# A change to a kernel

A Trainium2 kernel in raw Bass. Each change is traced through the code before it is run; then its result is given, and at the end why.

## The inputs

From the reference program:

~~~python
kernel_name = 'mk_decoder_preln_d2_seqx_r4_ab9c46'
~~~

The reference program's inputs, by name, type and shape:

~~~text
x: float32 [2, 1024, 256]
ctx_1024: float32 [2, 64, 256]
mask_SxS2_ik0: int32 [1024, 64]
L0_attn_W_in: float32 [512, 256]
L0_attn_W_dt: float32 [16, 256]
L0_attn_b_dt: float32 [16]
L0_attn_W_B: float32 [1024, 256]
L0_attn_W_C: float32 [1024, 256]
L0_attn_W_out: float32 [256, 256]
L0_attn_A_log: float32 [16]
L0_xattn_Wq: float32 [256, 256]
L0_xattn_bq: float32 [256]
L0_xattn_Wk: float32 [256, 256]
L0_xattn_bk: float32 [256]
L0_xattn_Wv: float32 [256, 256]
L0_xattn_bv: float32 [256]
L0_xattn_Wo: float32 [256, 256]
L0_xattn_bo: float32 [256]
L0_ffn_kernel: bfloat16 [256, 256]
L0_ffn_input_scale: float32 [1]
L0_ffn_kernel_scale: float32 [1]
L0_ffn_bias: bfloat16 [256]
L1_attn_Wq: float32 [256, 1024]
L1_attn_Wkv: float32 [256, 2048]
L1_attn_Wout: float32 [1024, 256]
L1_attn_b_out: float32 [256]
L1_attn_pos_emb: float32 [64, 64]
L1_xattn_w_q: float32 [256, 1024]
L1_xattn_w_k: float32 [256, 1024]
L1_xattn_w_v: float32 [256, 1024]
L1_xattn_out_w: float32 [256, 1024]
L1_xattn_out_b: float32 [256]
L1_ffn_w1: float32 [8, 256, 704]
L1_ffn_w3: float32 [8, 256, 704]
L1_ffn_w2: float32 [8, 704, 256]
~~~

## The kernel

This version passes the check below. Parts that the changes do not touch are left out, as marked.

~~~python
from contextlib import ExitStack
import numpy as np
import concourse.bass as bass
from concourse import mybir
ALU = mybir.AluOpType
ACT = mybir.ActivationFunctionType
AX = mybir.AxisListType
F32 = mybir.dt.float32
BF16 = mybir.dt.bfloat16
I32 = mybir.dt.int32
I16 = mybir.dt.int16
P = 128
B = 2
S = 1024
D = 256
H = 16
# ... lines 17 to 19 left out
HP = D // H
SC = 64
DH = 64
INNER = H * DH
PAIRS = H // 2
# ... lines 25 to 27 left out
KNOTS = 64
WB = 256
BLOCKS = S // WB
UT = 4
LEVELS = 6
MAGIC = 1.5 * 2.0 ** 23
# ... lines 34 to 38 left out
def make_signals(nc, ctx, stage, names):
    return {name: ctx.enter_context(nc.semaphore(f"{stage}_{name}")) for name in names.split()}
# ... lines 41 to 44 left out
class Chain:
    def __init__(self, engine, sem):
        self.engine, self.sem, self.count = engine, sem, 0
    def __call__(self, instruction):
        self.count += 1
        instruction.then_inc(self.sem, 1)
        self.engine.wait_ge(self.sem, self.count)
    def tick(self, instruction):
        self.count += 1
        instruction.then_inc(self.sem, 1)
    def sync(self):
        self.engine.wait_ge(self.sem, self.count)
# ... lines 57 to 66 left out
def psum_banks(ctx, nc, stage):
    return ctx.enter_context(nc.psum_tensor(f"banks_{stage}", [P, 8, 512], F32))
def spread(ap, *dims):
    return ap.broadcast_to(list(dims))
def norm_vector(nc, dve, link, sig, call, x, h, work):
# ... lines 72 to 78 left out
    nc.vector.tensor_scalar(veps[:], mv[:, :, 1], LN_EPS, None, ALU.add).then_inc(sig["norm_var"], 1)
    dve.wait_ge(sig["norm_rstd"], call + 1)
    for lane in range(B):
        nc.vector.tensor_scalar(h[:, lane, :], x[:, lane, :], mv[:, lane, 0:1], rstd[:, lane:lane + 1],
                                ALU.subtract, ALU.mult).then_inc(sig["norm_h"], 1)
# ... lines 84 to 96 left out
def project_tensor(nc, pe, lhs_of, w, chunks, bank, bias=None, ones=None):
# ... lines 98 to 105 left out
def softmax_vector(nc, dve, link, sig, lane, scores, probs, top, total, inv, bias=None):
# ... lines 107 to 112 left out
    nc.vector.tensor_tensor(probs[:, lane, :, :], raw, spread(top[:, lane, :, None], P, H, SC),
                            ALU.subtract).then_inc(sig["scores_shifted"], 1)
# ... lines 115 to 128 left out
def build_constants(nc, a, keep):
    with ExitStack() as ctx:
        def sb(name, shape, dt=F32):
            return ctx.enter_context(nc.sbuf_tensor(f"c_{name}", shape, dt))
        sig = make_signals(nc, ctx, "c", "loaded pool dve masks ctx_turned ctx_t k0 v0 k1 v1 a_exp k0_t v1_out")
        bank = psum_banks(ctx, nc, "c")
# ... lines 135 to 173 left out
        def _(pool):
# ... lines 175 to 186 left out
            link.tick(nc.gpsimd.affine_select(out=keep["upper_neg"][:], in_=keep["upper_neg"][:],
                                              compare_op=ALU.is_ge, fill=NEVER, base=0, pattern=[[1, P]],
                                              channel_multiplier=-1))
            link.tick(nc.gpsimd.affine_select(out=block_mask[:], in_=block_mask[:], compare_op=ALU.is_ge, fill=0.0,
                                              base=0, pattern=[[-HP, 8]], channel_multiplier=1))
            link.sync()
            nc.gpsimd.affine_select(out=block_mask[:], in_=block_mask[:], compare_op=ALU.is_ge, fill=0.0,
                                    base=HP - 1, pattern=[[HP, 8]], channel_multiplier=-1).then_inc(sig["masks"], 1)
        @block.tensor
        def _(pe):
            pe.wait_ge(sig["loaded"], 16 * loads)
            pe.wait_ge(sig["masks"], 1)
# ... lines 199 to 213 left out
                last = nc.tensor.matmul(bank[:, 2, b * D:(b + 1) * D], keep["ones"][0:1, :], bv[0:1, :],
                                        start=False, stop=True)
# ... lines 216 to 234 left out
        def _(act):
# ... lines 236 to 238 left out
            for m in range(KC):
                nc.scalar.activation(k_t[:, m, :], bank[:, 1, m * P:(m + 1) * P], ACT.Identity,
                                     bias=bk[:, m:m + 1]).then_inc(sig["k0_t"], 1)
        @block.vector
        def _(dve):
# ... lines 244 to 250 left out
            turned = bank[:, 0, 0:KC * P].rearrange("p (k b s) -> p k b s", k=KC, b=B)
            nc.vector.tensor_copy(ctx_t[:], turned).then_inc(sig["ctx_t"], 1)
            for r in range(2):
                nc.vector.tensor_copy(ctx_tt[:, :, :, r, :], turned).then_inc(sig["ctx_t"], 1)
# ... lines 255 to 263 left out
            dve.wait_ge(sig["masks"], 1)
# ... lines 265 to 292 left out
def build_layer0(nc, a, keep, scratch):
    with ExitStack() as ctx:
        def sb(name, shape, dt=F32):
            return ctx.enter_context(nc.sbuf_tensor(f"l0_{name}", shape, dt))
        meet = {"arrived": ctx.enter_context(nc.semaphore("l0_meet_arrived")),
                "cleared": ctx.enter_context(nc.semaphore("l0_meet_cleared")),
                "left": ctx.enter_context(nc.semaphore("l0_meet_left"))}
        weights_loaded = ctx.enter_context(nc.semaphore("l0_weights_loaded"))
        bank = psum_banks(ctx, nc, "l0")
# ... lines 302 to 319 left out
        gate = sb("gate", [P, B, D])
# ... lines 321 to 335 left out
        probs_t = sb("probs_t", [P, B, PAIRS, P])
        top = sb("top", [P, B, H])
        total = sb("total", [P, B, H])
        inv = sb("inv", [P, B, H])
# ... lines 340 to 351 left out
        ident, ones, state = keep["ident"], keep["ones"], keep["state"]
        sig = make_signals(
            nc, ctx, "l0",
            "x_loaded dve act norm_var norm_rstd norm_h norm_turned norm_ht xzdt bt bt_out ct ct_out "
            "xz_out xz_gate brows brows_out dt_abs dt_ln decay cum cum_out esums xd rows rows_out lmat gmat mmat "
            "ssd y y_turned y_t out out_q q0 scores scores_shifted probs probs_turned probs_t av "
            "hq hq_turned hq_t ffn h_rev q1 q1_out k1 k1_out v1 v1_out x_out stored")
# ... lines 359 to 396 left out
        def _(pe):
# ... lines 398 to 413 left out
            with pe.Fori(0, TILES) as c:
# ... lines 415 to 436 left out
                nc.tensor.matmul(bank[:, 3, 0:B * H], keep["upper"][:], flat, start=True, stop=True)
                nc.tensor.matmul(bank[:, 3, B * H:2 * B * H], ones[:], flat, start=True, stop=True).then_inc(sig["cum"], 1)
# ... lines 439 to 506 left out
                for lane in range(B):
                    pe.wait_ge(sig["probs_t"], lane + 1)
# ... lines 509 to 517 left out
                project_tensor(nc, pe, lambda k, lane: y_t[:, k, lane, :], wo0, KC, bank[:, 1, :], bo, ones).then_inc(
# ... lines 519 to 541 left out
        def _(act):
            link = Chain(act, sig["act"])
            def turned(call):
                act.wait_ge(sig["norm_turned"], call + 1)
                nc.scalar.copy(h_t[:], bank[:, 0, :].rearrange("p (k b t) -> p k b t", k=KC, b=B)).then_inc(
                    sig["norm_ht"], 1)
            def y_turned(call):
                act.wait_ge(sig["y_turned"], call + 1)
                nc.scalar.copy(y_t[:], bank[:, 0, :].rearrange("p (k b t) -> p k b t", k=KC, b=B)).then_inc(
# ... lines 551 to 555 left out
            with act.Fori(0, TILES) as c:
                link.count = 0
                turned(NORM_MAMBA)
                act.wait_ge(sig["xzdt"], 1)
                for lane in range(B):
                    nc.scalar.copy(xz[:, lane, :], bank[:, 1 + lane, :]).then_inc(sig["xz_out"], 1)
                act.wait_ge(sig["dt_abs"], 1)
                link(nc.scalar.activation(dt_abs[:], dt_abs[:], ACT.Exp, scale=-1.0))
                nc.scalar.activation(dt_abs[:], dt_abs[:], ACT.Ln, bias=1.0).then_inc(sig["dt_ln"], 1)
                for half in range(2):
                    act.wait_ge(sig["bt"], half + 1)
                    nc.scalar.copy(half_of(b_t, half), pair_of_banks(4 + 2 * half)).then_inc(sig["bt_out"], 1)
                act.wait_ge(sig["xz_out"], B)
                nc.scalar.activation(gate[:], xz[:, :, D:2 * D], ACT.Exp, scale=-1.0).then_inc(sig["xz_gate"], 1)
                act.wait_ge(sig["brows"], 1)
                nc.scalar.copy(b_rows[:, 0, :], pair_of_banks(1)).then_inc(sig["brows_out"], 1)
                act.wait_ge(sig["brows"], 2)
                nc.scalar.copy(b_rows[:, 1, :], pair_of_banks(4)).then_inc(sig["brows_out"], 1)
# ... lines 574 to 579 left out
                turned(NORM_CROSS)
                act.wait_ge(sig["out_q"], 1)
                for m in range(KC):
                    nc.scalar.activation(q0[:, m, :, :].rearrange("p b t -> p (b t)"),
                                         bank[:, 1, m * 256:(m + 1) * 256], ACT.Identity,
                                         bias=bq[:, m:m + 1]).then_inc(sig["q0"], 1)
# ... lines 586 to 588 left out
                for lane in range(B):
                    act.wait_ge(sig["probs_turned"], lane + 1)
                    nc.scalar.copy(probs_t[:, lane].rearrange("p m t -> p (m t)"),
                                   pair_of_banks(4 + 2 * lane)).then_inc(sig["probs_t"], 1)
                y_turned(1)
                act.wait_ge(sig["hq_turned"], 1)
                nc.scalar.copy(hq_t[:].rearrange("p k b t -> p (k b t)"), bank[:, 0, 0:256].bitcast(BF16)).then_inc(
                    sig["hq_t"], 1)
                turned(TURN_SELF)
                nc.scalar.copy(h_rev[:, :, :, ::-1],
                               bank[:, 0, :].rearrange("p (k b t) -> p k b t", k=KC, b=B)).then_inc(sig["h_rev"], 1)
                for half in range(2):
                    act.wait_ge(sig["q1"], half + 1)
                    nc.scalar.mul(half_of(q1, half), pair_of_banks(4 + 2 * half), DH ** -0.5).then_inc(sig["q1_out"], 1)
                act.wait_ge(sig["v1"], 1)
                nc.scalar.copy(v1[:, 0, :], pair_of_banks(4)).then_inc(sig["v1_out"], 1)
                act.wait_ge(sig["v1"], 2)
                nc.scalar.copy(v1[:, 1, :], pair_of_banks(6)).then_inc(sig["v1_out"], 1)
                end_of_pass(act, "scalar", c, meet)
        @block.vector
        def _(dve):
# ... lines 610 to 612 left out
            def add_to_x(call):
                dve.wait_ge(sig["out"], call + 1)
                link(nc.vector.tensor_tensor(x[:], x[:], bank[:, 1, :].rearrange("p (b d) -> p b d", b=B), ALU.add))
            with dve.Fori(0, TILES) as c:
                link.count = 0
# ... lines 618 to 620 left out
                link(nc.vector.tensor_tensor(dt_raw[:], bank[:, 3, 0:B * H].rearrange("p (b h) -> p b h", b=B),
                                             spread(keep["b_dt"][:, None, :], P, B, H), ALU.add))
                nc.vector.scalar_tensor_tensor(dt_abs[:], dt_raw[:], -1.0, dt_raw[:], ALU.mult, ALU.max).then_inc(sig["dt_abs"], 1)
                dve.wait_ge(sig["dt_ln"], 1)
                link(nc.vector.scalar_tensor_tensor(dt[:], dt_raw[:], 0.0, dt_abs[:], ALU.max, ALU.add))
                nc.vector.tensor_tensor(decay[:], dt[:], spread(keep["a_neg"][:, None, :], P, B, H),
                                        ALU.mult).then_inc(sig["decay"], 1)
                dve.wait_ge(sig["xz_out"], B)
                link(nc.vector.tensor_tensor(xs[:].rearrange("p b (h c) -> p b h c", h=H),
                                             xz[:, :, 0:D].rearrange("p b (h c) -> p b h c", h=H),
                                             spread(dt[:, :, :, None], P, B, H, HP), ALU.mult))
# ... lines 632 to 639 left out
                nc.vector.tensor_tensor(sums[:, 2], sums[:, 1], sums[:, 0], ALU.subtract).then_inc(sig["cum_out"], 1)
                for lane in range(B):
                    dve.wait_ge(sig["rows"], lane + 1)
                    for r in range(2):
                        for m in range(PAIRS):
                            last = nc.vector.scalar_tensor_tensor(
# ... lines 646 to 648 left out
                                ALU.subtract, ALU.min)
                    last.then_inc(sig["rows_out"], 1)
                dve.wait_ge(sig["esums"], 1)
                nc.vector.tensor_tensor(xd[:].rearrange("p b (h c) -> p b h c", h=H),
                                        xs[:].rearrange("p b (h c) -> p b h c", h=H),
                                        spread(esums[:, 2, :, :, None], P, B, H, HP), ALU.mult).then_inc(sig["xd"], 1)
                dve.wait_ge(sig["xz_gate"], 1)
                link(nc.vector.tensor_scalar(gate[:], gate[:], 1.0, None, ALU.add))
                link(nc.vector.reciprocal(gate[:], gate[:]))
                link(nc.vector.tensor_tensor(gate[:], gate[:], xz[:, :, D:2 * D], ALU.mult))
                for lane in range(B):
# ... lines 660 to 662 left out
                    nc.vector.tensor_tensor(lmat[:, lane].rearrange("p r m t -> p (r m t)"),
                                            lmat[:, lane].rearrange("p r m t -> p (r m t)"),
                                            bank[:, at:at + 4, :].rearrange("p n c -> p (n c)"),
                                            ALU.mult).then_inc(sig["mmat"], 1)
# ... lines 667 to 669 left out
                for r in range(2):
                    link(nc.vector.tensor_tensor(
                        y5[:, :, :, r, :], bank[:, 5 + r, 0:D].rearrange("p (b m c) -> p b m c", b=B, m=PAIRS),
                        spread(e5[:, 0, :, :, r, None], P, B, PAIRS, HP), ALU.mult))
                link(nc.vector.tensor_tensor(y[:], y[:], bank[:, 4, :].rearrange("p (b d) -> p b d", b=B), ALU.add))
                nc.vector.tensor_tensor(y[:], y[:], gate[:], ALU.mult).then_inc(sig["y"], 1)
                inc = bank[:, 7, :].rearrange("p (b m r c) -> p b m r c", b=B, m=PAIRS, r=2)
                for r in range(2):
                    half = slice(r * 64, r * 64 + 64)
                    link(nc.vector.tensor_tensor(state[half], state[half],
                                                 spread(e5[half, 1, :, :, r, None], 64, B, PAIRS, HP), ALU.mult))
                for r in range(2):
                    half = slice(r * 64, r * 64 + 64)
                    link(nc.vector.tensor_tensor(state[half], state[half], inc[half, :, :, r, :], ALU.add))
                add_to_x(0)
                norm_vector(nc, dve, link, sig, NORM_CROSS, x, h, norm_work)
                for lane in range(B):
                    softmax_vector(nc, dve, link, sig, lane,
                                   pair_of_banks(4 + 2 * lane).rearrange("p (h s) -> p h s", h=H), probs, top,
                                   total, inv)
                for lane in range(B):
                    softmax_total(nc, dve, link, sig, lane, probs, total, inv)
                dve.wait_ge(sig["av"], 1)
                nc.vector.tensor_tensor(y[:].rearrange("p b (h c) -> p b h c", h=H),
                                        bank[:, 1, :].rearrange("p (b h c) -> p b h c", b=B, h=H),
                                        spread(inv[:, :, :, None], P, B, H, HP), ALU.mult).then_inc(sig["y"], 1)
# ... lines 696 to 698 left out
                link(nc.vector.tensor_scalar(v8[:], h_bf[:].rearrange("p b d -> p (b d)"), keep["inv_s_in"][:, 0:1],
                                             None, ALU.mult))
# ... lines 701 to 703 left out
                link(nc.vector.tensor_scalar(y_bf[:], bank[:, 1, :].rearrange("p (b d) -> p b d", b=B),
                                             keep["s_out"][:, 0:1], None, ALU.mult))
                link(nc.vector.tensor_tensor(y_bf2[:], y_bf[:], spread(keep["ffn_bias"][:, None, :], P, B, D), ALU.add))
                nc.vector.tensor_tensor(x[:], x[:], y_bf2[:], ALU.add).then_inc(sig["x_out"], 1)
# ... lines 708 to 714 left out
SLOTS = 4
CAP = KNOTS - 1.5
def build_attention(nc, a, keep, scratch):
    with ExitStack() as ctx:
        def sb(name, shape, dt=F32):
            return ctx.enter_context(nc.sbuf_tensor(f"at_{name}", shape, dt))
        meet = {"arrived": ctx.enter_context(nc.semaphore("at_meet_arrived")),
                "cleared": ctx.enter_context(nc.semaphore("at_meet_cleared")),
                "left": ctx.enter_context(nc.semaphore("at_meet_left"))}
        ready = ctx.enter_context(nc.semaphore("at_ready"))
        bank = psum_banks(ctx, nc, "at")
        q = sb("q", [DH, SLOTS, S])
        k = sb("k", [DH, SLOTS, S])
        v = sb("v", [P, SLOTS, TILES, DH])
# ... lines 729 to 743 stand in the diff
        flags = sb("flags", [1, BLOCKS], I32)
        tanhs = sb("tanhs", [P, UT, WB])
        gates = sb("gates", [P, UT, WB])
        posn = sb("posn", [P, UT, WB])
# ... lines 748 to 757 stand in the diff
        cope = sb("cope", [P, 2, UT, S])
# ... lines 759 to 776 stand in the diff
        def stored(n):
            return sig["stored_odd"] if n % 2 else sig["stored_even"]
        def while_low(eng, n, g, blk, body, counts):
            eng.wait_ge(sig["flag"], g * (BLOCKS - 1) + blk)
            flag = eng.value_load(flags[0:1, blk:blk + 1])
            with eng.If(flag > 0):
                body(n, g, blk)
                if blk + 1 < BLOCKS:
                    while_low(eng, n, g, blk + 1, body, counts)
            with eng.Else():
                for name, added in counts(blk):
                    if added:
                        eng.sem_inc(sig[name], added)
        block = ctx.enter_context(nc.Block())
        @block.sync
        def _(sp):
            sp.dma_start(pos[:], a["L1_attn_pos_emb"]).then_inc(ready, 16)
            def load(slot, head):
                for src, dst in ((scratch["q"], q), (scratch["k"], k)):
                    sp.dma_start(dst[:, slot, :], src.rearrange("b (h d) t -> d (b h) t", d=DH)[
# ... lines 797 to 802 left out
            with sp.Fori(0, passes) as i:
                for n in range(count):
                    sp.wait_ge(sig["out"], n + 1)
                    slot, u = units[n]
                    sp.dma_start(
                        scratch["o"][bass.ds(i * SLOTS + slot, 1), u * UT * P:(u + 1) * UT * P, :].rearrange(
                            "o (t p) d -> p (o t) d", p=P), out[:, n % 2]).then_inc(stored(n), 16)
                    if u == TILES // UT - 1:
                        load(slot, ((i + 1) % passes) * SLOTS + slot)
                for n in (0, 1):
                    sp.wait_ge(stored(n), 16 * (count // 2))
                end_of_pass(sp, "sync", i + 1, meet)
            for slot in range(SLOTS):
                sp.wait_ge(slot_loaded[slot], 48 * (passes + 1))
        @block.gpsimd
# ... lines 818 to 832 stand in the diff
                    pe.wait_ge(sig["table_out"], g)
                for t in range(UT):
                    at = (u * UT + t) * P
                    last = nc.tensor.matmul(bank[:, 7, t * KNOTS:(t + 1) * KNOTS], q[:, slot, at:at + P], pos[:],
                                            start=True, stop=True)
                last.then_inc(sig["table"], 1)
            def gate_scores(n, g, blk):
                slot, u = units[n]
                if g or blk:
                    pe.wait_ge(sig["gate"], g * BLOCKS + blk)
                for t in range(UT):
                    at = (u * UT + t) * P
                    last = nc.tensor.matmul(bank[:, t // 2, (t % 2) * WB:(t % 2 + 1) * WB], q[:, slot, at:at + P],
                                            k[:, slot, blk * WB:(blk + 1) * WB], start=True, stop=True)
                last.then_inc(sig["gate_sim"], 1)
            def count_low(g, blk):
                pe.wait_ge(sig["low"], g * (BLOCKS - 1) + blk + 1)
                nc.tensor.matmul(bank[0:1, 7, 0:UT], ones[:, 0:1], low[:], start=True, stop=True).then_inc(
                    sig["counted"], 1)
            def next_block(n, g, blk):
                gate_scores(n, g, blk)
                if blk + 1 < BLOCKS:
                    count_low(g, blk)
            def more_blocks(n, g):
                while_low(pe, n, g, 1, next_block,
                          lambda blk: (("gate_sim", BLOCKS - blk), ("counted", BLOCKS - 1 - blk)))
            def attend(n, t):
                slot, u = units[n]
                at = (u * UT + t) * P
                done = n * UT + t
                if done:
                    pe.wait_ge(sig["logits"], done)
                for m in range(2):
                    last = nc.tensor.matmul(bank[:, 2 + m, :], q[:, slot, at:at + P],
                                            k[:, slot, m * 512:(m + 1) * 512], start=True, stop=True)
                last.then_inc(sig["sim"], 1)
            def turn_and_apply(n, t):
                slot, u = units[n]
                done = n * UT + t
                pe.wait_ge(sig["exp"], done + 1)
                if done:
                    pe.wait_ge(sig["turned_out"], done)
                for m in range(TILES):
                    last = nc.tensor.transpose(bank[:, 4 + m // 4, (m % 4) * P:(m % 4 + 1) * P],
                                               logits[:, done % 2, m * P:(m + 1) * P], ident[:])
                last.then_inc(sig["turned"], 1)
                pe.wait_ge(sig["turned_out"], done + 1)
                if t == 0 and n:
                    pe.wait_ge(sig["out"], n)
                for m in range(TILES):
                    last = nc.tensor.matmul(bank[:, 6, t * DH:(t + 1) * DH], probs_t[:, done % 2, m * P:(m + 1) * P],
                                            v[:, slot, m, :], start=(m == 0), stop=(m == TILES - 1))
                if t == UT - 1:
                    last.then_inc(sig["av"], 1)
            def begin(i, n, g):
                slot, u = units[n]
                if u == 0:
                    pe.wait_ge(slot_loaded[slot], (i + (2 if n == count else 1)) * 48)
                make_table(n, g)
                gate_scores(n, g, 0)
            pe.wait_ge(slot_loaded[0], 48)
            make_table(0, 0)
            gate_scores(0, 0, 0)
            count_low(0, 0)
            more_blocks(0, 0)
            end_of_pass(pe, "tensor", 0, meet)
            with pe.Fori(0, passes) as i:
                begin(i, 1, 0)
                for n in range(count):
# ... lines 902 to 908 left out
                    if n + 1 < count:
                        begin(i, n + 2, n + 1)
                end_of_pass(pe, "tensor", i + 1, meet)
        @block.scalar
        def _(act):
            def gate(n, g, blk):
                done = g * BLOCKS + blk
                act.wait_ge(sig["gate_sim"], done + 1)
                nc.scalar.activation(tanhs[:].rearrange("p t n -> p (t n)"),
                                     bank[:, 0:2, :].rearrange("p n c -> p (n c)"), ACT.Tanh,
                                     scale=0.5).then_inc(sig["act"], 1)
                act.wait_ge(sig["act"], done + 1)
                if done:
                    act.wait_ge(sig["gate_used"], done)
                nc.scalar.activation(gates[:], tanhs[:], ACT.Copy, scale=0.5, bias=0.5).then_inc(sig["gate"], 1)
            def fill(n, g):
# ... lines 925 to 937 stand in the diff
                nc.scalar.copy(probs_t[:, done % 2, :], bank[:, 4:6, :].rearrange("p n c -> p (n c)")).then_inc(
# ... lines 939 to 944 stand in the diff
                gate(1, 0, 0)
                for n in range(count):
                    for t in range(UT):
# ... lines 948 to 953 stand in the diff
                        gate(n + 2, n + 1, 0)
# ... lines 955 to 961 stand in the diff
                    link.tick(make(t))
                link.sync()
            def load_table(g):
                dve.wait_ge(sig["table"], g + 1)
                if g:
                    dve.wait_ge(sig["filled"], g)
# ... lines 968 to 980 stand in the diff
                        posn[:, t, :], gates[:, t, :], caps[:], carry[:, t:t + 1] if blk else -0.5, ALU.add, ALU.min)
                    if t < UT - 1:
                        link.tick(scan)
                scan.then_inc(sig["gate_used"], 1)
                dve.wait_ge(sig["gate_used"], g * BLOCKS + blk + 1)
                link.sync()
# ... lines 987 to 1060 stand in the diff
                    counts.append(link.count)
                    encode(n, g, blk)
                def skipped(blk):
                    return (("dve", link.count - counts[blk - 1]), ("gate_used", BLOCKS - blk),
                            ("low", BLOCKS - 1 - blk), ("flag", BLOCKS - 1 - blk))
                while_low(dve, n, g, 1, body, skipped)
            def logits_of(n, t):
                done = n * UT + t
                dve.wait_ge(sig["sim"], done + 1)
                if t == 0 and n:
                    dve.wait_ge(sig["filled"], n)
                if done >= 2:
                    dve.wait_ge(sig["turned"], done - 1)
# ... lines 1074 to 1089 stand in the diff
            end_of_pass(dve, "vector", 0, meet)
            with dve.Fori(0, passes) as i:
# ... lines 1092 to 1100 stand in the diff
        def sb(name, shape, dt=F32):
            return ctx.enter_context(nc.sbuf_tensor(f"l1_{name}", shape, dt))
        meet = {"arrived": ctx.enter_context(nc.semaphore("l1_meet_arrived")),
                "cleared": ctx.enter_context(nc.semaphore("l1_meet_cleared")),
                "left": ctx.enter_context(nc.semaphore("l1_meet_left"))}
        weights_loaded = ctx.enter_context(nc.semaphore("l1_weights_loaded"))
        bank = psum_banks(ctx, nc, "l1")
        w_out = sb("w_out", [P, PAIRS, D])
        wq = sb("wq", [P, KC, INNER])
        wo = sb("wo", [P, PAIRS, D])
        b_out = sb("b_out", [1, D])
        bo = sb("bo", [1, D])
        weight_loads = 5
        x = sb("x", [P, B, D])
        o = sb("o", [P, B, INNER])
# ... lines 1116 to 1123 left out
        probs_t = sb("probs_t", [P, B, PAIRS, P])
        top = sb("top", [P, B, H])
        total = sb("total", [P, B, H])
        inv = sb("inv", [P, B, H])
# ... lines 1128 to 1131 left out
        ident, ones = keep["ident"], keep["ones"]
        sig = make_signals(
            nc, ctx, "l1",
            "rows_loaded expert_loaded dve norm_var norm_rstd norm_h norm_turned norm_ht o_turned o_t out q "
            "q_out scores scores_shifted probs probs_turned probs_t av o gate up expgate hidden ffn x_out "
# ... lines 1137 to 1175 left out
        def _(pe):
# ... lines 1177 to 1183 left out
            with pe.Fori(0, TILES) as c:
# ... lines 1185 to 1187 left out
                project_tensor(nc, pe, lambda k, lane: o_t[:, lane, k, :], w_out, PAIRS, bank[:, 1, :], b_out,
                               ones).then_inc(sig["out"], 1)
# ... lines 1190 to 1214 left out
                for lane in range(B):
                    pe.wait_ge(sig["probs_t"], lane + 1)
                    for m in range(PAIRS):
                        last = nc.tensor.matmul(bank[:, 2 * lane + m // 4, (m % 4) * P:(m % 4 + 1) * P],
                                                probs_t[:, lane, m, :],
# ... lines 1220 to 1225 left out
                project_tensor(nc, pe, lambda k, lane: o_t[:, lane, k, :], wo, PAIRS, bank[:, 1, :], bo,
                               ones).then_inc(sig["out"], 1)
# ... lines 1228 to 1230 left out
                for w, first, done in ((w1, 2, sig["gate"]), (w3, 5, sig["up"])):
# ... lines 1232 to 1238 left out
                    last.then_inc(done, 1)
# ... lines 1240 to 1249 left out
        def _(act):
            def pair_of_banks(n):
                return bank[:, n:n + 2, :].rearrange("p n c -> p (n c)")
            def turned(call):
                act.wait_ge(sig["norm_turned"], call + 1)
                nc.scalar.copy(h_t[:], bank[:, 0, :].rearrange("p (k b t) -> p k b t", k=KC, b=B)).then_inc(
                    sig["norm_ht"], 1)
            def o_turned(call):
                for lane in range(B):
                    act.wait_ge(sig["o_turned"], call * B + lane + 1)
                    nc.scalar.copy(o_t[:, lane].rearrange("p m t -> p (m t)"), pair_of_banks(4 + 2 * lane)).then_inc(
                        sig["o_t"], 1)
            with act.Fori(0, TILES) as c:
                o_turned(0)
                turned(0)
                for half in range(2):
                    act.wait_ge(sig["q"], half + 1)
                    nc.scalar.mul(q[:, 4 * half:4 * half + 4, :, :].rearrange("p m b t -> p (m b t)"),
                                  pair_of_banks(4 + 2 * half), DH ** -0.5).then_inc(sig["q_out"], 1)
# ... lines 1269 to 1271 left out
                for lane in range(B):
                    act.wait_ge(sig["probs_turned"], lane + 1)
                    nc.scalar.copy(probs_t[:, lane].rearrange("p m t -> p (m t)"),
                                   pair_of_banks(4 + 2 * lane)).then_inc(sig["probs_t"], 1)
                o_turned(1)
                turned(1)
                act.wait_ge(sig["gate"], 1)
                gate = bank[:, 2:5, :].rearrange("p n (f t) -> p (n f) t", f=2)
                for rows, chunks in parts:
                    nc.scalar.activation(hidden[rows, chunks, :], gate[rows, chunks, :], ACT.Exp, scale=-1.0).then_inc(
# ... lines 1282 to 1284 left out
        def _(dve):
            link = Chain(dve, sig["dve"])
            def add_to_x(call):
                dve.wait_ge(sig["out"], call + 1)
                link(nc.vector.tensor_tensor(x[:], x[:], bank[:, 1, :].rearrange("p (b d) -> p b d", b=B), ALU.add))
            with dve.Fori(0, TILES) as c:
                link.count = 0
                dve.wait_ge(sig["rows_loaded"], 64)
                link(nc.vector.tensor_scalar(mask_add[:], mask[:], 0.0, MASKED, ALU.is_equal, ALU.mult))
                add_to_x(0)
                norm_vector(nc, dve, link, sig, 0, x, h, norm_work)
                for lane in range(B):
                    softmax_vector(nc, dve, link, sig, lane, bank[:, 4 + 2 * lane:6 + 2 * lane, :].rearrange(
                        "p n (h s) -> p (n h) s", s=SC), probs, top, total, inv, bias=mask_add)
                for lane in range(B):
                    softmax_total(nc, dve, link, sig, lane, probs, total, inv)
                for lane in range(B):
                    dve.wait_ge(sig["av"], lane + 1)
                    nc.vector.tensor_tensor(o[:, lane, :].rearrange("p (h d) -> p h d", h=H),
                                            bank[:, 2 * lane:2 * lane + 2, :].rearrange("p n (h d) -> p (n h) d", d=DH),
                                            spread(inv[:, lane, :, None], P, H, DH), ALU.mult).then_inc(sig["o"], 1)
                add_to_x(1)
                norm_vector(nc, dve, link, sig, 1, x, h, norm_work)
                gate = bank[:, 2:5, :].rearrange("p n (f t) -> p (n f) t", f=2)
# ... lines 1309 to 1316 left out
                for rows, chunks in parts:
                    nc.vector.tensor_tensor(hidden[rows, chunks, :], hidden[rows, chunks, :], up[rows, chunks, :],
                                            ALU.mult).then_inc(sig["hidden"], 1)
                dve.wait_ge(sig["ffn"], 1)
                nc.vector.tensor_tensor(x[:], x[:], bank[:, 1, :].rearrange("p (b d) -> p b d", b=B),
                                        ALU.add).then_inc(sig["x_out"], 1)
                end_of_pass(dve, "vector", c, meet)
def build(nc, a, result):
    with ExitStack() as ctx:
        def sb(name, shape, dt=F32):
            return ctx.enter_context(nc.sbuf_tensor(f"keep_{name}", shape, dt))
        keep = {
            "ident": sb("ident", [P, P]), "ident_bf": sb("ident_bf", [P, P], BF16),
            "upper": sb("upper", [P, P]), "upper_neg": sb("upper_neg", [P, P]), "ones": sb("ones", [P, P]),
# ... lines 1331 to 1364 left out
~~~

## The check

Each version is built for the chip and then run in the instruction-level simulator with its race detector on. The run must end, and the outputs must be finite and agree with the reference within bounds. A version can fail by a data race, a semaphore race, a deadlock, NaN or inf, wrong values, a read of memory that it has not written, or a refusal by the build. The simulator fills memory that was never written with NaN and refuses most reads of bytes that still belong to an earlier tile.

## Change 1, to the kernel above

~~~diff
--- before.py
+++ after.py
@@ -729,15 +729,12 @@
         pos = sb("pos", [DH, KNOTS])
         ones = sb("ones", [P, WB])
         caps = sb("caps", [P, WB])
-        places = sb("places", [P, WB])
-        places16 = sb("places16", [P, WB], I16)
-        table = sb("table", [P, UT, 2 * KNOTS])
-        window = sb("window", [P, UT, 2 * KNOTS])
+        lifts = sb("lifts", [P, LEVELS, WB], I16)
+        table = sb("table", [P, UT, KNOTS + 1])
         slopes = sb("slopes", [P, UT, KNOTS])
-        start16 = sb("start16", [P, UT], I16)
-        start_bits = sb("start_bits", [P, LEVELS, UT], I16)
-        start = sb("start", [P, UT])
-        before = sb("before", [P, UT])
+        last_floor = sb("last_floor", [P, UT])
+        last_base = sb("last_base", [P, UT])
+        last_slope = sb("last_slope", [P, UT])
         carry = sb("carry", [P, UT])
         low = sb("low", [P, UT])
         low_sum = sb("low_sum", [1, 1])
@@ -748,10 +745,11 @@
         rounded = sb("rounded", [P, UT, WB])
         floors = sb("floors", [P, UT, WB])
         below = sb("below", [P, UT, WB])
-        dist = sb("dist", [P, UT, WB], I16)
-        moved = sb("moved", [P, UT, WB], I16)
+        floors16 = sb("floors16", [P, UT, WB], I16)
         steps16 = sb("steps16", [P, UT, WB], I16)
+        lifted = sb("lifted", [P, LEVELS - 1, UT, WB], I16)
         masks = sb("masks", [P, LEVELS, UT, WB], I16)
+        held = sb("held", [P, UT, WB // 2])
         routed = sb("routed", [P, UT, WB])
         passed = sb("passed", [P, UT, WB])
         base = sb("base", [P, UT, WB])
@@ -759,18 +757,19 @@
         logits = sb("logits", [P, 2, S])
         probs_t = sb("probs_t", [P, 2, S])
         top = sb("top", [P, UT])
-        minus_top = sb("minus_top", [P, UT])
-        total = sb("total", [P, UT])
+        minus_top = sb("minus_top", [P, 2, UT])
+        total = sb("total", [P, 2, UT])
         inv = sb("inv", [P, UT])
         out = sb("out", [P, 2, UT, DH])
         ident = keep["ident"]
         sig = make_signals(
             nc, ctx, "at",
-            "dve act gate_sim gate gate_used low counted flag filled table table_out sim logits exp turned "
+            "dve act gate_sim gate gate_used floors floors16 slopes laid low counted flag filled table table_out sim logits exp turned "
             "turned_out av out stored_even stored_odd")
         pass_range = numbers(sig)
         units = [(slot, u) for slot in range(SLOTS) for u in range(TILES // UT)]
         units.append(units[0])
+        READY = 16 + 2 + LEVELS
         count = len(units) - 1
         passes = B * H // SLOTS
         slot_loaded = [ctx.enter_context(nc.semaphore(f"at_slot{slot}_loaded")) for slot in range(SLOTS)]
@@ -818,15 +817,17 @@
         def _(pool):
             nc.gpsimd.memset(ones[:], 1.0).then_inc(ready, 1)
             nc.gpsimd.memset(caps[:], CAP).then_inc(ready, 1)
-            nc.gpsimd.iota(places16[:], pattern=[[1, WB]], base=0, channel_multiplier=0).then_inc(ready, 1)
-            pool.wait_ge(ready, 19)
-            nc.gpsimd.tensor_copy(places[:], places16[:]).then_inc(ready, 1)
+            for level in range(LEVELS):
+                h = 1 << level
+                nc.gpsimd.iota(lifts[:, level, :], pattern=[[0, WB // (2 * h)], [h, 2], [-1, h]], base=h - 1,
+                               channel_multiplier=0).then_inc(ready, 1)
+            pool.wait_ge(ready, READY)
             end_of_pass(pool, "gpsimd", 0, meet, pass_range)
             with pool.Fori(0, passes) as i:
                 end_of_pass(pool, "gpsimd", i + 1, meet, pass_range)
         @block.tensor
         def _(pe):
-            pe.wait_ge(ready, 20)
+            pe.wait_ge(ready, READY)
             def make_table(n, g):
                 slot, u = units[n]
                 if g:
@@ -925,13 +926,20 @@
                 act.wait_ge(sig["table_out"], g + 1)
                 nc.scalar.copy(cope[:, n % 2, :, WB:S], spread(table[:, :, KNOTS - 1:KNOTS], P, UT, S - WB)).then_inc(
                     sig["filled"], 1)
+            def help_encode(g):
+                act.wait_ge(sig["slopes"], g + 1)
+                nc.scalar.copy(routed[:].rearrange("p t (r n) -> p t r n", n=KNOTS),
+                               spread(slopes[:, :, None, :], P, UT, WB // KNOTS, KNOTS)).then_inc(sig["laid"], 1)
+                act.wait_ge(sig["floors"], g + 1)
+                nc.scalar.activation(floors16[:], floors[:], ACT.Copy, bias=-MAGIC).then_inc(sig["floors16"], 1)
             def more_blocks(n, g):
                 while_low(act, n, g, 1, gate, lambda blk: (("gate", BLOCKS - blk), ("act", BLOCKS - blk)))
             def exponential(n, t):
                 done = n * UT + t
                 act.wait_ge(sig["logits"], done + 1)
                 nc.scalar.activation(logits[:, done % 2, :], logits[:, done % 2, :], ACT.Exp,
-                                     bias=minus_top[:, t:t + 1], accum_out=total[:, t:t + 1]).then_inc(sig["exp"], 1)
+                                     bias=minus_top[:, n % 2, t:t + 1],
+                                     accum_out=total[:, n % 2, t:t + 1]).then_inc(sig["exp"], 1)
             def turned(n, t):
                 done = n * UT + t
                 act.wait_ge(sig["turned"], done + 1)
@@ -939,6 +947,7 @@
                     sig["turned_out"], 1)
             gate(0, 0, 0)
             fill(0, 0)
+            help_encode(0)
             more_blocks(0, 0)
             end_of_pass(act, "scalar", 0, meet)
             with act.Fori(0, passes) as i:
@@ -948,6 +957,7 @@
                         exponential(n, t)
                         if t == 0:
                             fill(n + 1, n)
+                            help_encode(n)
                         turned(n, t)
                     more_blocks(n + 1, n)
                     if n + 1 < count:
@@ -955,7 +965,7 @@
                 end_of_pass(act, "scalar", i + 1, meet)
         @block.vector
         def _(dve):
-            dve.wait_ge(ready, 20)
+            dve.wait_ge(ready, READY)
             link = Chain(dve, sig["dve"])
             def each_tile(make):
                 for t in range(UT):
@@ -968,13 +978,20 @@
                 nc.vector.tensor_scalar(table[:, :, 0:KNOTS], bank[:, 7, 0:UT * KNOTS].rearrange(
                     "p (t n) -> p t n", t=UT), DH ** 0.5, None, ALU.mult).then_inc(sig["table_out"], 1)
                 dve.wait_ge(sig["table_out"], g + 1)
-                link(nc.vector.tensor_copy(table[:, :, KNOTS:2 * KNOTS],
-                                           spread(table[:, :, KNOTS - 1:KNOTS], P, UT, KNOTS)))
+                link(nc.vector.tensor_copy(table[:, :, KNOTS:KNOTS + 1], table[:, :, KNOTS - 1:KNOTS]))
+                nc.vector.tensor_tensor(slopes[:], table[:, :, 1:KNOTS + 1], table[:, :, 0:KNOTS],
+                                        ALU.subtract).then_inc(sig["slopes"], 1)
+            def halves(ap, h):
+                windows = ap.rearrange("p t (i c r) -> p t i c r", c=2, r=h)
+                return windows[:, :, :, 0, :], windows[:, :, :, 1, :]
             def encode(n, g, blk, between=None):
                 between = between or (lambda t: None)
                 between(0)
                 if blk:
-                    link(nc.vector.tensor_copy(carry[:], posn[:, :, WB - 1]))
+                    link.tick(nc.vector.tensor_copy(carry[:], posn[:, :, WB - 1]))
+                    link.tick(nc.vector.tensor_copy(last_floor[:], floors[:, :, WB - 1]))
+                    link.tick(nc.vector.tensor_copy(last_base[:], base[:, :, WB - 1]))
+                    link.sync()
                 dve.wait_ge(sig["gate"], g * BLOCKS + blk + 1)
                 for t in range(UT):
                     scan = nc.vector.tensor_tensor_scan(
@@ -987,74 +1004,81 @@
                 if blk + 1 < BLOCKS:
                     nc.vector.tensor_scalar(low[:], posn[:, :, WB - 1], CAP, None, ALU.is_lt).then_inc(sig["low"], 1)
                 link(nc.vector.tensor_scalar(rounded[:], posn[:], MAGIC, None, ALU.add))
+                for t in range(UT):
+                    scan = nc.vector.tensor_tensor_scan(
+                        floors[:, t, :], ones[:], rounded[:, t, :], last_floor[:, t:t + 1] if blk else MAGIC - 1.0,
+                        ALU.add, ALU.min)
+                    if blk or t < UT - 1:
+                        link.tick(scan)
                 if blk:
-                    link(nc.vector.tensor_copy(carry[:], rounded[:, :, 0]))
-                    link.tick(nc.vector.tensor_scalar(before[:], carry[:], 1.0, None, ALU.subtract))
-                    link(nc.vector.tensor_scalar(start[:], carry[:], MAGIC, None, ALU.subtract))
-                    link(nc.vector.tensor_copy(start16[:], start[:]))
-                    for level in range(LEVELS):
-                        link.tick(nc.vector.tensor_scalar(start_bits[:, level, :], start16[:], 1 << level, None,
-                                                          ALU.bitwise_and))
-                    link(nc.vector.tensor_copy(window[:], table[:]))
-                    for level in range(LEVELS):
-                        width = 2 * KNOTS - (1 << level)
-                        link(nc.vector.copy_predicated(window[:, :, 0:width],
-                                                       spread(start_bits[:, level, :, None], P, UT, width),
-                                                       window[:, :, 1 << level:(1 << level) + width]))
-                    win = window
+                    link.sync()
+                    link(nc.vector.tensor_scalar(floors16[:], floors[:], MAGIC, None, ALU.subtract))
                 else:
-                    win = table
-                link.tick(nc.vector.tensor_tensor(slopes[:], win[:, :, 1:KNOTS + 1], win[:, :, 0:KNOTS],
-                                                  ALU.subtract))
-                each_tile(lambda t: nc.vector.tensor_tensor_scan(
-                    floors[:, t, :], ones[:], rounded[:, t, :], before[:, t:t + 1] if blk else MAGIC - 1.0,
-                    ALU.add, ALU.min))
-                if blk:
-                    for t in range(UT):
-                        link.tick(nc.vector.scalar_tensor_tensor(
-                            dist[:, t, :], places[:], carry[:, t:t + 1], floors[:, t, :], ALU.add, ALU.subtract))
-                else:
-                    link.tick(nc.vector.scalar_tensor_tensor(
-                        dist[:], spread(places[:, None, :], P, UT, WB), MAGIC, floors[:], ALU.add, ALU.subtract))
+                    scan.then_inc(sig["floors"], 1)
+                    dve.wait_ge(sig["floors"], g + 1)
+                    link.sync()
                 link.tick(nc.vector.scalar_tensor_tensor(below[:], floors[:], MAGIC, posn[:], ALU.subtract,
                                                          ALU.subtract))
-                link(nc.vector.tensor_tensor(steps16[:, :, 1:WB], floors[:, :, 1:WB], floors[:, :, 0:WB - 1],
-                                             ALU.subtract))
+                if blk == 0:
+                    dve.wait_ge(sig["floors16"], g + 1)
+                link.tick(nc.vector.tensor_tensor(steps16[:, :, 1:WB], floors16[:, :, 1:WB], floors16[:, :, 0:WB - 1],
+                                                  ALU.subtract))
+                for level in range(1, LEVELS):
+                    h = 1 << level
+                    starts = floors16[:].rearrange("p t (i r) -> p t i r", r=h)[:, :, :, 0:1]
+                    link.tick(nc.vector.tensor_tensor(
+                        lifted[:, level - 1].rearrange("p t (i r) -> p t i r", r=h),
+                        spread(starts, P, UT, WB // h, h),
+                        spread(lifts[:, level, None, :], P, UT, WB).rearrange("p t (i r) -> p t i r", r=h), ALU.add))
+                lower, upper = halves(masks[:, 0], 1)
+                lower_floors, upper_floors = halves(floors16[:], 1)
+                link.tick(nc.vector.tensor_scalar(lower, lower_floors, 1, None, ALU.bitwise_and))
+                link.tick(nc.vector.tensor_scalar(upper, upper_floors, 1, 1, ALU.bitwise_and, ALU.bitwise_xor))
+                link.sync()
+                for level in range(1, LEVELS):
+                    link.tick(nc.vector.tensor_scalar(masks[:, level], lifted[:, level - 1], 1 << level, None,
+                                                      ALU.bitwise_and))
                 if blk + 1 < BLOCKS:
                     dve.wait_ge(sig["counted"], g * (BLOCKS - 1) + blk + 1)
                     link(nc.vector.tensor_reduce(low_sum[:], bank[0:1, 7, 0:UT], AX.X, ALU.add))
                     nc.vector.tensor_copy(flags[:, blk + 1:blk + 2], low_sum[:]).then_inc(sig["flag"], 1)
                 between(1)
-                for level in range(LEVELS):
-                    if level == LEVELS // 2:
+                if blk:
+                    link.tick(nc.vector.tensor_copy(last_slope[:], routed[:, :, WB - 1]))
+                    link.sync()
+                    link(nc.vector.tensor_copy(routed[:].rearrange("p t (r n) -> p t r n", n=KNOTS),
+                                               spread(slopes[:, :, None, :], P, UT, WB // KNOTS, KNOTS)))
+                else:
+                    link.sync()
+                    dve.wait_ge(sig["laid"], g + 1)
+                for level in reversed(range(LEVELS)):
+                    h = 1 << level
+                    lower, upper = halves(routed[:], h)
+                    lower_mask, upper_mask = halves(masks[:, level], h)
+                    kept = held[:].rearrange("p t (i r) -> p t i r", r=h)
+                    link(nc.vector.tensor_copy(kept, lower))
+                    link(nc.vector.copy_predicated(lower, lower_mask, upper))
+                    link(nc.vector.copy_predicated(upper, upper_mask, kept))
+                    if level == 3:
                         between(2)
-                    link(nc.vector.tensor_scalar(masks[:, level], dist[:], 1 << level, level, ALU.bitwise_and,
-                                                 ALU.logical_shift_right))
-                    if level == LEVELS - 1:
-                        break
-                    link(nc.vector.tensor_tensor(moved[:], dist[:], masks[:, level], ALU.mult))
-                    link(nc.vector.tensor_tensor(dist[:], dist[:], moved[:], ALU.subtract))
-                    far = 1 << level
-                    link(nc.vector.tensor_tensor(dist[:, :, 0:WB - far], dist[:, :, 0:WB - far], moved[:, :, far:WB],
-                                                 ALU.max))
-                between(3)
-                link(nc.vector.tensor_copy(routed[:].rearrange("p t (r n) -> p t r n", n=KNOTS),
-                                           spread(slopes[:, :, None, :], P, UT, WB // KNOTS, KNOTS)))
-                for level in reversed(range(LEVELS)):
-                    far = 1 << level
-                    link(nc.vector.copy_predicated(routed[:, :, WB - 1:far - 1:-1],
-                                                   masks[:, level, :, WB - 1:far - 1:-1],
-                                                   routed[:, :, WB - 1 - far::-1]))
-                link.tick(nc.vector.tensor_copy(passed[:, :, 0:1], win[:, :, 0:1]))
+                    if level == 0:
+                        between(3)
+                if blk:
+                    link(nc.vector.tensor_tensor(last_floor[:], floors[:, :, 0], last_floor[:], ALU.subtract))
+                    link.tick(nc.vector.tensor_tensor(passed[:, :, 0], last_floor[:], last_slope[:], ALU.mult))
+                else:
+                    link.tick(nc.vector.tensor_copy(passed[:, :, 0:1], table[:, :, 0:1]))
                 link.tick(nc.vector.tensor_tensor(passed[:, :, 1:WB], steps16[:, :, 1:WB], routed[:, :, 0:WB - 1],
                                                   ALU.mult))
                 link.sync()
                 each_tile(lambda t: nc.vector.tensor_tensor_scan(
-                    base[:, t, :], ones[:], passed[:, t, :], 0.0, ALU.mult, ALU.add))
-                link(nc.vector.scalar_tensor_tensor(routed[:], below[:], -0.5, routed[:], ALU.add, ALU.mult))
+                    base[:, t, :], ones[:], passed[:, t, :], last_base[:, t:t + 1] if blk else 0.0,
+                    ALU.mult, ALU.add))
+                link(nc.vector.scalar_tensor_tensor(below[:], below[:], -0.5, routed[:], ALU.add, ALU.mult))
                 if blk == 1:
                     dve.wait_ge(sig["filled"], g + 1)
-                link(nc.vector.tensor_tensor(cope[:, n % 2, :, blk * WB:(blk + 1) * WB], base[:], routed[:], ALU.subtract))
+                link(nc.vector.tensor_tensor(cope[:, n % 2, :, blk * WB:(blk + 1) * WB], base[:], below[:],
+                                             ALU.subtract))
             def more_blocks(n, g):
                 counts = []
                 def body(n, g, blk):
@@ -1074,16 +1098,20 @@
                 link(nc.vector.tensor_tensor_reduce(
                     logits[:, done % 2, :], bank[:, 2:4, :].rearrange("p n c -> p (n c)"), cope[:, n % 2, t, :],
                     1.0, -3.0e38, ALU.add, ALU.max, top[:, t:t + 1]))
-                nc.vector.tensor_scalar(minus_top[:, t:t + 1], top[:, t:t + 1], -1.0, None, ALU.mult).then_inc(
+                nc.vector.tensor_scalar(minus_top[:, n % 2, t:t + 1], top[:, t:t + 1], -1.0, None, ALU.mult).then_inc(
                     sig["logits"], 1)
             def finish(n):
                 dve.wait_ge(sig["exp"], UT * (n + 1))
-                link(nc.vector.reciprocal(inv[:], total[:]))
+                link(nc.vector.reciprocal(inv[:], total[:, n % 2]))
                 dve.wait_ge(sig["av"], n + 1)
                 if n >= 2:
                     dve.wait_ge(stored(n), 16 * (n // 2))
                 nc.vector.tensor_tensor(out[:, n % 2], bank[:, 6, 0:UT * DH].rearrange("p (t d) -> p t d", t=UT),
                                         spread(inv[:, :, None], P, UT, DH), ALU.mult).then_inc(sig["out"], 1)
+            def between(n, t):
+                logits_of(n, t)
+                if t == 0 and n:
+                    finish(n - 1)
             load_table(0)
             encode(0, 0, 0)
             more_blocks(0, 0)
@@ -1092,9 +1120,9 @@
                 link.count = 0
                 for n in range(count):
                     load_table(n)
-                    encode(n + 1, n, 0, lambda t: logits_of(n, t))
+                    encode(n + 1, n, 0, lambda t: between(n, t))
                     more_blocks(n + 1, n)
-                    finish(n)
+                finish(count - 1)
                 end_of_pass(dve, "vector", i + 1, meet)
 def build_layer1(nc, a, keep, scratch, result):
     with ExitStack() as ctx:
~~~

### Trace

1. The diff in order:
   - `lifts`, `last_floor`, `last_base`, `last_slope`, `floors16`, `lifted` and `held` come, and `table` shrinks to 65 columns.
   - `minus_top` and `total` gain an `n % 2` index.
   - Four semaphores are added: `floors floors16 slopes laid`. READY = 24.
   - Pool runs six iotas; PE and DVE wait for READY.
   - ACT gains `help_encode`, called after each `fill`.
   - `load_table` writes `slopes`.
   - `encode` gets new floors, masks, routing and carried state.
   - `finish(n-1)` moves behind `logits_of(n, 0)`, and `finish(count - 1)` ends the pass.

2. READY. The `pos` DMA gives 16, the memsets 2, the iotas 6, so 24. Every waiter uses the full total, so no partial DMA count can satisfy it. Each iota has WB/(2h)·2·h = 256 elements, which matches a `lifts` row. ACT does not read `lifts`, `ones` or `caps`.

3. Space, per partition, in KiB. q, k, v 40; pos, ones, caps, lifts, table, slopes about 7.3; six float work tiles 24; floors16, steps16, lifted, masks, held 2+2+10+12+2 = 28; routed, passed, base 12; cope 32; logits and probs_t 16; out 2. That makes about 161. The `keep` tiles are partly left out; about 46 KiB remain for them under the roughly 208 usable that the Trainium skill's SBUF page gives. Growth is about 8.7 KiB net, and nothing printed shows an overflow.

4. Is the butterfly right? `routed[j]` starts as `slopes[j mod 64]`. For a window of size h with first floor F = a·h+b, position r should hold v ≡ r mod h in [F, F+h-1]. `lifts` gives h-1-r in a lower window, so F+h-1-r has block a when r ≥ b and a+1 otherwise, which is exactly v's bit. In an upper window the extra h flips the bit, so the mask is set when the lower element is wanted. Example: h=2, F=3. r=0 gives 3+1=4, bit 1 clear, and v=4 agrees. r=1 gives 3, bit 1 set, and v=3 agrees. Floors step by 0 or 1, so the upper window's F' ≤ F+h and its values lie in the parent's 2h range.

5. Level 0 and the top end. The lower mask is `floors16 & 1`, the upper is that xor 1, matching h=1. `CAP` 62.5 rounds to 62, so needed slopes stay below 64; wrapped positions hold finite values that no floor asks for. Masks are now 32, 16 and so on instead of 0/1, but the removed code passed unshifted `start_bits` to `copy_predicated`, so nonzero is enough. `lower` is saved in `held` before it changes, and each of the three operations is linked. The shapes [P, 4, WB/2h, h] agree for mask, data and `kept`: three free dimensions at most.

6. Carried values. Block 0 starts at MAGIC-1, `passed[0]` = `table[0]`, and each later step adds step·slope[previous floor], so `base` is table[floor]. For blk 1 to 3, `last_floor`, `last_base` and `last_slope` supply the first element. Is `routed` still slopes at the old WB-1? The last product now goes into `below`, so it is. The copy to `last_slope` is synced before `routed` is refilled. `last_floor` becomes a difference only after the floor scans have been synced. `base - (below-0.5)·slope` equals base + (posn+0.5-floor)·slope, as wanted.

7. ACT against DVE on `floors16` and `floors`. In block 0 scans t=0..2 tick `dve` and t=3 increments `floors`; ACT waits only for the latter. Could t=0 be unfinished? The Trainium skill's PSUM page makes the VectorE queue strict FIFO, and `rows_out` in this kernel publishes many DVE writes through the last one. DVE then waits `floors` and syncs before `below`. It reads `floors16` only after `dve.wait_ge(sig["floors16"], g + 1)`. Earlier readers of `floors16` were synced in the preceding encode. DVE rewrites `floors` in block 1 only after that same wait.

8. `slopes` and `routed`. ACT waits `slopes`, copies, increments `laid`; DVE waits `laid` before level 5. Are old DVE reads of `routed` over? The `passed` product is covered by `link.sync()` and the last product is linked, both before the next `load_table` emits `slopes`. The next `slopes` write follows the previous `laid` wait, so ACT's read is over. `table` has `filled` for ACT's read and the `laid` chain for DVE's own subtract. The `slopes` subtract reads column 64 after a linked copy. No unordered pair is left here.

9. Skipped blocks. The new semaphores move only in block 0, outside `while_low`. The `dve` amount is computed from `link.count`, so changed tick counts follow. `gate_used`, `low` and `flag` keep one increment per block. Every linked group is drained before encode ends.

10. Double buffers. `exponential(n+1, t)` writes `total[(n+1) % 2]`, last read by `finish(n-1)`. ACT waits `logits` for (n+1, t), issued after that linked reciprocal. `logits_of(n+2, 0)` overwrites `minus_top[n % 2]` after `finish(n)` waited exp ≥ 4(n+1). For `top[:, 0]` at n+1, the wait `turned` ≥ 4n+3 implies exp and hence the `logits` increment of (n, 0). `stored(n)` for n=2 wants 16, unit 0's store, so `out[:, 0]` is free.

11. Does the later `finish` lock up? For n=1: DVE issues `logits_of(1, 0)` needing sim 5, then waits exp 4 and av 1. ACT finished `exponential(0, 3)` and `turned(0, 3)` before `more_blocks(1, 0)`. PE waits `out` ≥ 1 only in `turn_and_apply(1, 0)`, after its transposes and `turned_out`. ACT's `turned(1, 0)` now follows `help_encode(1)`, which needs `floors` 2. DVE reaches that after `finish(0)` and gate 2, the latter issued by `gate(2, 1, 0)` earlier. None needs PE past sim 5. PE's loop lines 902-908 are left out, but `counted` is waited for after `floors`, so either place of `count_low` still has its inputs.

12. Ends of the pass. `begin(i, 8, 7)` at n=6 needs slot 0 reloaded; SP does that after out 2, given during n=2. At n=7 `finish(6)` runs inside encode and `finish(7)` after the loop, so SP sees out 8 and both stored counts reach 64. Bank 6 is rewritten only after `out`, or after the pass barrier. All four `between` calls happen: 0, 1, level 3, level 0. The inner parameter does not hide the outer function from the lambda.

13. Legality. ACT.Copy with immediate bias -MAGIC has the form that `gates` uses; the small integers are exact in the fp32 fma and fit int16. Bit operations pair only with bit operations. All Pool outputs are in SBUF. `steps16[0]` is neither written nor read.

14. The riskiest new access is the ACT write of `routed` and `floors16` inside DVE's encode; the waits on `laid` and `floors16` close it, and the `slopes` and `floors` increments close the opposite direction. No fault follows from the printed lines. What remains is builder treatment of the three-dimensional iota pattern, and the unseen `keep` total. The forecast is a pass.

Verdict before the run: it passes the check (chance of passing: 85 in 100).

### Result

The version passed the check.

## Why change 1 passed

A near version failed with a data race:

~~~text
PsumBankConflict: PSUM bank conflict (core 0): DVE READ(banks_at) and the earlier PE WRITE(banks_at) both use PSUM bank 6, partitions 0-31, and nothing orders them: the earlier instruction is PE instruction #2651 and engine DVE is only synchronized with PE instructions through #2633.
Prior Instruction I-1387 :  PE Matmult out=[dt.float32@banks_at_set+3328:[[4096, 128], [1, 64]]] in=[dt.float32@at_v_set+448:[[2048, 128], [1, 64]], dt.float32@at_probs_t_set+896:[[2048, 128], [1, 128]]] start_tensor_calc=False stop_tensor_calc=True tile_size=(128, 128) tile_position=(0, 0) 
[cut]
~~~

From that version to this one:

~~~diff
--- before.py
+++ after.py
@@ -879,9 +879,8 @@
                 last.then_inc(sig["turned"], 1)
                 pe.wait_ge(sig["turned_out"], done + 1)
-                if t == 0 and n >= 2:
-                    pe.wait_ge(sig["out"], n - 1)
+                if t == 0 and n:
+                    pe.wait_ge(sig["out"], n)
                 for m in range(TILES):
-                    col = (n % 2 * UT + t) * DH
-                    last = nc.tensor.matmul(bank[:, 6, col:col + DH], probs_t[:, done % 2, m * P:(m + 1) * P],
+                    last = nc.tensor.matmul(bank[:, 6, t * DH:(t + 1) * DH], probs_t[:, done % 2, m * P:(m + 1) * P],
                                             v[:, slot, m, :], start=(m == 0), stop=(m == TILES - 1))
                 if t == UT - 1:
@@ -1108,10 +1107,10 @@
                 if n >= 2:
                     dve.wait_ge(stored(n), 16 * (n // 2))
-                nc.vector.tensor_tensor(out[:, n % 2], bank[:, 6, n % 2 * UT * DH:(n % 2 + 1) * UT * DH].rearrange("p (t d) -> p t d", t=UT),
+                nc.vector.tensor_tensor(out[:, n % 2], bank[:, 6, 0:UT * DH].rearrange("p (t d) -> p t d", t=UT),
                                         spread(inv[:, :, None], P, UT, DH), ALU.mult).then_inc(sig["out"], 1)
             def between(n, t):
-                if t == 1 and n:
+                logits_of(n, t)
+                if t == 0 and n:
                     finish(n - 1)
-                logits_of(n, t)
             load_table(0)
             encode(0, 0, 0)
~~~

Change 1 moves `finish(n - 1)` to after `logits_of(n, 0)`, inside the next unit's encode. DVE's read of bank 6 for unit n-1 can then come up beside PE's first AV matmuls for unit n. What keeps them apart is `if t == 0 and n:` with `pe.wait_ge(sig["out"], n)`. PE starts those matmuls only when `finish(n - 1)` has raised `out`, and `finish` itself reads only after `av` reaches n. Unit 0 of a later pass is behind `end_of_pass`.

The near version gave each unit parity half of bank 6 and relaxed the wait to `sig["out"], n - 1`. The blamed matmul writes at 3328 = 6·512 + 256: the odd half, t = 0, and 448 = 7·64 makes it m = 7. The message names the DVE side only as a read of bank 6; likely it is `finish(n - 1)` reading the even half. The columns are disjoint but the bank is the same, and nothing ordered them.

The deciding rule comes from the message and from the Trainium skill's PSUM page: two engines must be ordered per bank and 32-partition quadrant, not per address. By that page the near version risks `PSUM_COLLISION` on a chip (not run).

The handoffs of `routed`, `slopes`, `floors` and `floors16` between ACT and DVE are closed by `laid`, `floors16`, `slopes` and `floors`.

The trace in hindsight. The forecast was right. Steps 11 and 12 hold the deciding line: PE waits `out` before the AV matmuls, so "Bank 6 is rewritten only after `out`". Three details are false. Step 3, "about 8.7 KiB net": the growth is 8,712 bytes, 8.5 KiB. Step 9, "`gate_used`, `low` and `flag` keep one increment per block": `low` and `flag` rise only for blocks 0 to 2, three per unit. Step 11, "gate 2": DVE waits for 1·4 + 0 + 1 = 5, which `gate(2, 1, 0)` raises. None alters the argument. Step 11 rested partly on left-out PE loop lines and step 3 on the unseen `keep` total. The pass settles, for the builder, the iota pattern and the space; for the simulator, the publication of four scans by the last one's increment.

To carry over. When an evacuation of PSUM is moved into the next unit's work, check that the matmuls that next write that bank wait for the evacuation, even when they use other columns of it.
